# A change to a kernel

A Trainium2 kernel in Tile. Each change is traced through the code before it is run; then its result is given, and at the end why.

## The inputs

From the reference program:

~~~python
kernel_name = 'mk_adaln_d1_jaxref_r4_69b49a'
~~~

The reference program's inputs, by name, type and shape:

~~~text
L0_attn_out: float32 [4, 2048, 256]
L0_attn_Ww: float32 [256, 256]
L0_attn_Wr: float32 [256, 256]
L0_attn_decay: float32 [4]
L0_attn_log_alpha: float32 [4]
L0_ffn_w1_w: float32 [1024, 256]
L0_ffn_w1_s: float32 [1024]
L0_ffn_w2_w: float32 [1024, 256]
L0_ffn_w2_s: float32 [1024]
L0_ffn_h1_w: float32 [1024, 1024]
L0_ffn_h1_s: float32 [1024]
L0_ffn_h2_w: float32 [1024, 1024]
L0_ffn_h2_s: float32 [1024]
L0_ffn_w3_w: float32 [256, 1024]
L0_ffn_w3_s: float32 [256]
L0_c: float32 [4, 256]
L0_wmod: float32 [256, 1536]
~~~

## The kernel

This version passes the check below.

~~~python
from contextlib import ExitStack
import numpy as np
import concourse.bass as bass
import concourse.tile as tile
from concourse import mybir
from concourse._compat import with_exitstack
F32 = mybir.dt.float32
FR = mybir.dt.float32r
BF = mybir.dt.bfloat16
I32 = mybir.dt.int32
AF = mybir.ActivationFunctionType
ALU = mybir.AluOpType
AX = mybir.AxisListType
PSUM = bass.MemoryType.PSUM
DRAM = bass.MemoryType.DRAM
P = 128
C = 64
K = 32
IDENT, UNIT = 0, 128
KEPT = 128 + 8 * K
DIFF, STRICT, PROW, TAIL = (KEPT + n for n in (0, 64, 128, 192))
NCONST = KEPT + 193
def constants():
    i = np.arange(P)
    t = (i % C)[:, None]
    col = np.arange(C)[None, :]
    out = np.zeros((P, NCONST), np.float32)
    out[:, IDENT:IDENT + P] = np.eye(P)
    unit = np.zeros((P, 8, K), np.float32)
    for n in range(8):
        unit[i, n, 4 * n + i // K] = 1.0
    out[:, UNIT:UNIT + 8 * K] = unit.reshape(P, -1)
    out[:, DIFF:DIFF + C] = np.maximum(col - t, 0)
    out[:, STRICT:STRICT + C] = col > t
    out[:, PROW:PROW + C] = np.arange(C)
    out[:, TAIL] = C - 1 - i % C
    return out
def over(ap, dim, n):
    shape = list(ap.shape)
    shape.insert(dim, n)
    return ap.unsqueeze(dim).to_broadcast(shape)
@with_exitstack
def adaln_block_kernel(ctx: ExitStack, tc: tile.TileContext, x_in, ww, wr, decay, log_alpha, w1, w2, h1, h2, w3, scol,
                       s3, c_t, wmod, consts, out):
    nc = tc.nc
    B, T, D = x_in.shape
    H = decay.shape[0]
    HID = w1.shape[1]
    NK, NH = D // P, HID // P
    NS = T // C
    N = B * C
    EPS = 1e-5
    cp = ctx.enter_context(tc.tile_pool(name="const", bufs=1))
    ps2 = ctx.enter_context(tc.tile_pool(name="ps2", bufs=2, space=PSUM))
    ps1 = ctx.enter_context(tc.tile_pool(name="ps1", bufs=1, space=PSUM))
    pf = ctx.enter_context(tc.tile_pool(name="pf", bufs=3, space=PSUM))
    dp = ctx.enter_context(tc.tile_pool(name="dram", bufs=1, space=DRAM))
    kept = cp.tile([P, KEPT], F32, name="kept")
    ident = kept[:, IDENT:IDENT + P]
    unit = kept[:, UNIT:UNIT + 8 * K].rearrange("q (c i) -> q c i", i=K)
    wwT = cp.tile([P, NK, D], F32, name="wwT")
    wrT = cp.tile([P, NK, D], F32, name="wrT")
    sc = cp.tile([P, 4, NH], F32, name="sc")
    LT = cp.tile([P, 4, C], F32, name="LT")
    NLT = cp.tile([P, 4, C], F32, name="NLT")
    gpT = cp.tile([P, 2, C], F32, name="gpT")
    gtail = cp.tile([P, H], F32, name="gtail")
    gC = cp.tile([P, 2], F32, name="gC")
    mod = cp.tile([P, 4, 2, D], F32, name="mod")
    modT = cp.tile([P, 4, B], F32, name="modT")
    half = cp.tile([P, 8], F32, name="half")
    SA, CA, GA, GB = range(4)
    fw1 = cp.tile([P, NK, HID], FR, name="fw1")
    fw2 = cp.tile([P, NK, HID], FR, name="fw2")
    fh1 = cp.tile([P, NH, HID], FR, name="fh1")
    fh2 = cp.tile([P, NH, HID], FR, name="fh2")
    fw3 = cp.tile([P, NH, D], FR, name="fw3")
    flag = cp.tile([1, 1], I32, name="flag")
    ys = [cp.tile([P, 2, D], F32, name=f"y{n}") for n in range(4)]
    rks = [cp.tile([P, 2, D], F32, name=f"rk{n}") for n in range(2)]
    keys = cp.tile([P, 2, 2, 2, C + 1], F32, name="keys")
    v = cp.tile([P, 2, D], F32, name="v")
    rem = cp.tile([P, 2, D], F32, name="rem")
    rkg = cp.tile([P, 2, 2, 2, C], F32, name="rkg")
    hid = cp.tile([P, 2, D], F32, name="hid")
    wkgs = [cp.tile([P, 2, D], F32, name=f"wkg{n}") for n in range(2)]
    ITs = [cp.tile([P, 8, C], F32, name=f"IT{n}") for n in range(2)]
    NMTs = [cp.tile([P, 8, C], F32, name=f"NMT{n}") for n in range(2)]
    E = cp.tile([P, 8, C], F32, name="E")
    S = cp.tile([P, 2, 4, C], F32, name="S")
    U = cp.tile([P, K, K], F32, name="U")
    Z = cp.tile([P, 8, K], F32, name="Z")
    Dm = cp.tile([P, 8, K], F32, name="Dm")
    d1 = dp.tile([4, 8, K, K], F32, name="d1")
    d2 = dp.tile([K, 4, 8, K], F32, name="d2")
    nc.vector.memset(half, -0.5)
    nc.gpsimd.memset(keys, 0.0)
    nc.gpsimd.memset(S, 0.0)
    nc.gpsimd.memset(E, 0.0)
    nc.gpsimd.memset(wkgs[0], 0.0)
    ap = ctx.enter_context(tc.tile_pool(name="att", bufs=1))
    st = ctx.enter_context(tc.tile_pool(name="stats", bufs=2))
    mark = {}
    def after(name):
        return tc.issue_after(mark[name])
    def move(out, in_):
        mark["moved"] = nc.sync.dma_start(out=out, in_=in_).ins
    def flat(t):
        return t.rearrange("q n d -> q (n d)")
    def heads(t):
        return t.rearrange("q n (a d) -> q (n a) d", d=C)
    def load(s):
        for b in range(2):
            move(out=ys[s % 4][C * b:C * b + C],
                              in_=x_in[b::2, s * C:(s + 1) * C, :].rearrange("q t d -> t q d"))
    def moments(x):
        mv = st.tile([P, 2, 2], F32, tag="mv", name="mv")
        for n in range(2):
            bs = st.tile([P, 6], F32, tag="bs", name="bs")
            nc.vector.bn_stats(bs, x[:, n, :])
            nc.vector.bn_aggr(mv[:, n, :], bs)
        rs = st.tile([P, 2], F32, tag="rs", name="rs")
        nc.vector.tensor_scalar(rs, mv[:, :, 1], EPS, None, ALU.add)
        nc.gpsimd.tensor_tensor(rs, rs, half[:, 0:2], ALU.pow)
        return mv, rs
    def local_norms(s):
        x, rk = ys[s % 4], rks[s % 2]
        mv, rs = moments(x)
        for n in range(2):
            nc.vector.scalar_tensor_tensor(hid[:, n, :], x[:, n, :], mv[:, n, 0:1], mod[:, CA, n, :],
                                           ALU.subtract, ALU.mult)
            nc.vector.scalar_tensor_tensor(hid[:, n, :], hid[:, n, :], rs[:, n:n + 1], mod[:, SA, n, :],
                                           ALU.mult, ALU.add)
        sq = ap.tile([P, 2, D], F32, tag="tmp", name="sq")
        nc.scalar.activation(sq, hid, AF.Square)
        rn = st.tile([P, 8], F32, tag="rn", name="rn")
        nc.vector.tensor_reduce(rn, heads(sq), AX.X, ALU.add)
        mark["norms"] = nc.vector.tensor_scalar(rn, rn, 1e-24, None, ALU.max).ins
        nc.gpsimd.tensor_tensor(rn, rn, half, ALU.pow)
        nc.gpsimd.tensor_tensor(heads(rk), heads(hid), over(rn, 2, C), ALU.mult)
    def local_residual(s, h=None):
        x, h = ys[s % 4], hid if h is None else h
        t = ap.tile([P, 2, D], F32, tag="tmp", name="gh")
        nc.gpsimd.tensor_tensor(t, h, mod[:, GA], ALU.mult)
        nc.gpsimd.tensor_tensor(x, x, t, ALU.add)
    def local_keys(s, first=False):
        rk, wkg = rks[s % 2], wkgs[s % 2]
        tp = ps2.tile([P, 2, 2, 2, P], F32, tag="a2", name="tp")
        for a, src in enumerate((hid, rk)):
            for p in range(2):
                for n in range(2):
                    nc.tensor.transpose(tp[:, a, p, n, :], src[:, n, p * P:(p + 1) * P], ident)
        hT = ap.tile([P, 2, 2, P], F32, tag="hT", name="hT")
        nc.scalar.copy(hT, tp[:, 0])
        k4 = keys.rearrange("q p n b t -> q (p n b) t")
        if s > 0:
            nc.vector.tensor_copy(k4[:, :, 0:1], k4[:, :, C:C + 1])
        nc.scalar.copy(k4[:, :, 1:C + 1], tp[:, 1].rearrange("q p n (b t) -> q (p n b) t", t=C))
        nc.gpsimd.tensor_tensor(rkg.rearrange("q p n b t -> q p (n b) t"),
                                keys.rearrange("q p n b t -> q p (n b) t")[:, :, :, 1:C + 1], over(gpT, 2, 4), ALU.mult)
        for b in range(2):
            if s > 0:
                move(out=wkg[C * b:C * b + 1], in_=rks[(s - 1) % 2][C * b + C - 1:C * b + C])
            move(out=wkg[C * b + 1:C * b + C], in_=rk[C * b:C * b + C - 1])
        mark["keys"] = nc.gpsimd.tensor_tensor(wkg.rearrange("q n (a d) -> q n a d", d=C), wkg.rearrange("q n (a d) -> q n a d", d=C),
                                over(over(gtail, 1, 2), 3, C), ALU.mult).ins
        if not first:
            local_residual(s)
        return hT
    def local_values(s, hT):
        vp = ps1.tile([P, 2, D], F32, tag="a1", name="vp")
        for n in range(2):
            for k in range(NK):
                nc.tensor.matmul(vp[:, n, :], lhsT=hT[:, k, n, :], rhs=wwT[:, k, :], start=k == 0, stop=k == NK - 1)
        nc.scalar.copy(v, vp)
    def local_keys_values(s):
        local_values(s, local_keys(s))
    def local_grams(s):
        IT, NMT = ITs[s % 2], NMTs[s % 2]
        G = ps2.tile([P, 2, 2, 256], F32, tag="a2", name="G")
        for p in range(2):
            for n in range(2):
                for h in range(2):
                    r = slice(C * h, C * h + C)
                    for b in range(2):
                        mark["grams"] = nc.tensor.matmul(G[C * b:C * b + C, h, p, n * (C + 1):(n + 1) * (C + 1)],
                                         lhsT=keys[r, p, n, b, 0:C], rhs=keys[r, p, n, b, :], start=True, stop=True).ins
        g4 = G.rearrange("q h p m -> q (h p) m")[:, :, 0:2 * (C + 1)].rearrange("q a (n t) -> q a n t", t=C + 1)
        nc.vector.tensor_tensor(NMT.rearrange("q (a n) t -> q a n t", n=2), g4[:, :, :, 0:C], over(NLT, 2, 2), ALU.mult)
        mark["masked"] = nc.vector.tensor_tensor(IT.rearrange("q (a n) t -> q a n t", n=2), g4[:, :, :, 1:C + 1], over(LT, 2, 2),
                                ALU.mult).ins
        for b in range(2):
            for k in range(2):
                r = slice(C * b + K * k, C * b + K * k + K)
                move(out=d1[2 * b + k].rearrange("u j i -> j u i"), in_=NMT[r, :, K * k:K * k + K])
        for g in range(4):
            move(out=U[K * g:K * g + K], in_=d1.rearrange("x u j i -> (x u) j i"))
        nc.gpsimd.tensor_scalar(Z, unit, 1.0, None, ALU.mult)
    def local_inverse(s, j0, j1):
        for j in range(j0, j1):
            n, w = j // 4 + 1, K - 1 - j
            t = ap.tile([P, 8, K], F32, tag="zt", name="zt")
            nc.vector.tensor_tensor(t[:, 0:n, 0:w], Z[:, 0:n, j:j + 1].to_broadcast([P, n, w]),
                                    over(U[:, j, j + 1:K], 1, n), ALU.mult)
            mark["inverse"] = nc.vector.tensor_tensor(Z[:, 0:n, j + 1:K], Z[:, 0:n, j + 1:K], t[:, 0:n, 0:w],
                                                      ALU.add).ins
    def local_blocks(s):
        dst = d2.rearrange("(c g) x u i -> g (x u) c i", g=4)
        for g in range(4):
            move(out=dst[g], in_=Z[K * g:K * g + K])
        for b in range(2):
            for k in range(2):
                r = slice(C * b + K * k, C * b + K * k + K)
                move(out=E[r, :, K * k:K * k + K], in_=d2[:, 2 * b + k])
        nc.vector.transpose(Dm, E[:, :, 0:K])
    def local_merge1(s):
        NMT = NMTs[s % 2]
        yp = ps1.tile([P, 8, K], F32, tag="a1", name="yp")
        for u in range(8):
            for b in range(2):
                a = C * b
                nc.tensor.matmul(yp[a + K:a + C, u, :], lhsT=NMT[a:a + K, u, K:C], rhs=Dm[a:a + K, u, :],
                                 start=True, stop=True)
        Y = ap.tile([P, 8, K], F32, tag="Y", name="Y")
        for b in range(2):
            r = slice(C * b + K, C * b + C)
            nc.scalar.copy(Y[r], yp[r])
        return Y
    def local_merge2(s, Y):
        ep = ps1.tile([P, 8, K], F32, tag="a1", name="ep")
        for u in range(8):
            for b in range(2):
                a = C * b
                nc.tensor.matmul(ep[a:a + K, u, :], lhsT=Y[a + K:a + C, u, :], rhs=E[a + K:a + C, u, K:C],
                                 start=True, stop=True)
        for b in range(2):
            r = slice(C * b, C * b + K)
            nc.scalar.copy(E[r, :, K:C], ep[r])
    UNITS = [(p, n, h, b) for p in range(2) for n in range(2) for h in range(2) for b in range(2)]
    def at(p, h):
        return slice(P * p + C * h, P * p + C * h + C)
    def rec_state(s):
        R = ps2.tile([P, 2, 512], F32, tag="a2", name="R")
        O = ps2.tile([P, 2, 512], F32, tag="a2", name="O")
        for p, n, h, b in UNITS:
            r, m = slice(C * h, C * h + C), (2 * n + p) * C
            nc.tensor.matmul(R[C * b:C * b + C, h, m:m + C], lhsT=keys[r, p, n, b, 0:C], rhs=S[r, b, 2 * p + n, :],
                             start=True, stop=True)
        for p, n, h, b in UNITS:
            r, m = slice(C * h, C * h + C), (2 * p + n) * C
            nc.tensor.matmul(O[r, b, m:m + C], lhsT=S[r, b, 2 * p + n, :], rhs=rkg[r, p, n, b, :],
                             start=p == 0 and n == 0, stop=False, skip_group_check=True)
        by = "q n (p h e) -> q h (n p) e"
        nc.vector.tensor_tensor(rem.rearrange(by, p=2, h=2), v.rearrange(by, p=2, h=2),
                                R[:, :, 0:256].rearrange("q h (m e) -> q h m e", e=C), ALU.subtract)
        return rem, O
    def rec_values(s, r):
        V = ps1.tile([P, 2, D], F32, tag="a1", name="V")
        for p, n, h, b in UNITS:
            q, u = slice(C * b, C * b + C), 4 * h + 2 * p + n
            nc.tensor.matmul(V[q, n, at(p, h)], lhsT=E[q, u, :], rhs=r[q, n, at(p, h)], start=True, stop=True)
        vn = ap.tile([P, 2, D], F32, tag="vn", name="vn")
        nc.scalar.copy(vn, V)
        return vn
    def rec_update(s, vn, O):
        wkg, IT = wkgs[s % 2], ITs[s % 2]
        first = O is None
        if first:
            O = ps2.tile([P, 2, 512], F32, tag="a2", name="O")
        for p, n, h, b in UNITS:
            q, u, m = slice(C * b, C * b + C), 4 * h + 2 * p + n, (2 * p + n) * C
            nc.tensor.matmul(O[C * h:C * h + C, b, m:m + C], lhsT=vn[q, n, at(p, h)], rhs=IT[q, u, :],
                             start=first and p == 0 and n == 0, stop=True, skip_group_check=True)
        SS = ps2.tile([P, 2, 512], F32, tag="a2", name="SS")
        for p, n, h, b in UNITS:
            q, m = slice(C * b, C * b + C), (2 * p + n) * C
            nc.tensor.matmul(SS[C * h:C * h + C, b, m:m + C], lhsT=wkg[q, n, at(p, h)], rhs=vn[q, n, at(p, h)],
                             start=True, stop=True)
        oT = ap.tile([P, 4, 2, C], F32, tag="oT", name="oT")
        nc.scalar.copy(oT.rearrange("q m b t -> q b m t"), O[:, :, 0:256].rearrange("q b (m t) -> q b m t", t=C))
        for p in range(2):
            m = slice(2 * p, 2 * p + 2)
            nc.vector.scalar_tensor_tensor(S[:, :, m, :].rearrange("q b m e -> q b (m e)"),
                                           S[:, :, m, :].rearrange("q b m e -> q b (m e)"), gC[:, p:p + 1],
                                           SS[:, :, p * P:(p + 1) * P], ALU.mult, ALU.add)
        return oT
    def rec_out(s, oT):
        y = ys[s % 4]
        ap_ = ps1.tile([P, 2, D], F32, tag="a1", name="ap_")
        for n in range(2):
            for p in range(2):
                nc.tensor.matmul(ap_[:, n, :], lhsT=oT[:, 2 * p + n].rearrange("q b t -> q (b t)"), rhs=wrT[:, p, :],
                                 start=p == 0, stop=p == 1)
        t = ap.tile([P, 2, D], F32, tag="tmp", name="ga")
        nc.vector.tensor_tensor(t, ap_, mod[:, GA], ALU.mult)
        nc.gpsimd.tensor_tensor(y, y, t, ALU.add)
    def split(to, a, eng=None):
        nc.scalar.copy(to[0], a)
        (eng or nc.vector).tensor_tensor(to[1], a, to[0].bitcast(F32), ALU.subtract)
    def ffn_norm(s, xn=None):
        y = ys[s % 4]
        mv, rs = moments(y)
        xn = ap.tile([P, 2, D], F32, tag="vn", name="xn") if xn is None else xn
        for n in range(2):
            nc.vector.tensor_scalar(xn[:, n, :], y[:, n, :], mv[:, n, 0:1], rs[:, n:n + 1], ALU.subtract, ALU.mult)
        return xn
    def ffn_turn(s, xn, fp, exact):
        tp = ps1.tile([P, NK, 2, P], F32, tag="a1", name="tpf")
        for k in range(NK):
            for n in range(2):
                nc.tensor.transpose(tp[:, k, n, :], xn[:, n, k * P:(k + 1) * P], ident)
        hm = ap.tile([P, NK, B, C], F32, tag="hm", name="hm")
        for k in range(NK):
            for b in range(B):
                nc.scalar.activation(hm[:, k, b, :], tp[:, k, b // 2, C * (b % 2):C * (b % 2) + C], AF.Identity,
                                     bias=modT[:, k, b:b + 1], scale=modT[:, 2 + k, b:b + 1])
        hm = hm.rearrange("q k b t -> q k (b t)")
        if not exact:
            return hm.unsqueeze(1)
        hs = fp.tile([P, 2, NK, N], FR, tag="hs", name="hs", bufs=1)
        split([hs[:, 0], hs[:, 1]], hm)
        return hs
    class Ffn:
        def __init__(self, s, hs, fp, exact):
            self.s, self.a, self.fp, self.exact = s, hs, fp, exact
            self.parts = 2 if exact else 1
            self.next = None
        def weights(self, w, src, o, n):
            if self.exact:
                return w[:, :, o:o + n]
            t = self.fp.tile([P, src.shape[0] // P, n], F32, tag="w", name="w", bufs=3)
            move(out=t, in_=src[:, o:o + n].rearrange("(k p) o -> p k o", p=P))
            return t
        def acts(self, o):
            if o == 0:
                self.next = self.fp.tile([P, self.parts, NH, N], FR if self.exact else F32, tag="act", name="act")
            to = self.next[:, 0, o, :]
            if self.exact:
                to = self.fp.tile([P, N], F32, tag="raw", name="raw", bufs=3)
            return to
        def done(self, o, to, eng=None):
            if self.exact:
                split([self.next[:, 0, o, :], self.next[:, 1, o, :]], to, eng)
            if o == NH - 1:
                self.a = self.next
        def product(self, ps, w, lhs_is_w=True, at=None):
            k_n = w.shape[1]
            for k in range(k_n):
                for i in range(self.parts):
                    a = self.a[:, i, k, :] if at is None else self.a[:, i, k, at]
                    wk = w[:, k, :]
                    self.end = nc.tensor.matmul(
                        ps, lhsT=wk if lhs_is_w else a, rhs=a if lhs_is_w else wk,
                        start=k == 0 and i == 0, stop=k == k_n - 1 and i == self.parts - 1).ins
        def gated(self, o):
            ps = pf.tile([P, 2, N], F32, tag="f", name="ps1")
            for n, (w, src) in enumerate(((fw1, w1), (fw2, w2))):
                self.product(ps[:, n, :], self.weights(w, src, o * P, P))
            to = self.acts(o)
            sg = self.fp.tile([P, N], F32, tag="sg", name="sg", bufs=2)
            nc.scalar.activation(sg, ps[:, 0, :], AF.Silu, scale=sc[:, 0, o:o + 1])
            nc.vector.scalar_tensor_tensor(to, ps[:, 1, :], sc[:, 1, o:o + 1], sg, ALU.mult, ALU.mult)
            self.done(o, to, nc.gpsimd)
        def hidden(self, layer, o):
            w, src = ((fh1, h1), (fh2, h2))[layer]
            ps = pf.tile([P, 2, N], F32, tag="f", name="ps2")
            self.product(ps[:, 0, :], self.weights(w, src, o * P, P))
            to = self.acts(o)
            nc.scalar.activation(to, ps[:, 0, :], AF.Gelu, scale=sc[:, 2 + layer, o:o + 1])
            self.done(o, to)
        def last(self, n):
            if n == 0:
                self.ps = pf.tile([P, 2, D], F32, tag="f", name="ps3")
            for d in (0,) if self.exact else range(0, D, P):
                w = self.weights(fw3, w3, d, D if self.exact else P)
                self.product(self.ps[:, n, d:d + w.shape[2]], w, False, slice(n * P, n * P + P))
            y = ys[self.s % 4]
            end = self.s == NS - 1
            if n == 1 or end:
                m = slice(n, n + 1) if end else slice(0, 2)
                t = ap.tile([P, 2, D], F32, tag="hm", name="gb")
                nc.vector.tensor_tensor(t[:, m], self.ps[:, m], mod[:, GB, m], ALU.mult)
                (nc.vector if end else nc.gpsimd).tensor_tensor(y[:, m], y[:, m], t[:, m], ALU.add)
                for b in range(2):
                    rows = out[b::2, self.s * C:(self.s + 1) * C, :].rearrange("q t d -> t q d")
                    nc.sync.dma_start(out=rows[:, m], in_=y[C * b:C * b + C, m])
    with tc.tile_pool(name="setup", bufs=1) as su:
        cT = su.tile([P, NK, B], F32, name="cT")
        move(out=cT, in_=c_t.rearrange("(k p) b -> p k b", p=P))
        wmv = wmod.rearrange("(k p) o -> p k o", p=P)
        wm = [su.tile([P, NK, 2 * D], F32, tag="st", name="wm", bufs=8) for _ in range(3)]
        move(out=wm[0], in_=wmv[:, :, 0:2 * D])
        load(0)
        dec = su.tile([P, 2, H], F32, name="dec")
        move(out=dec[:, 0, :], in_=decay.partition_broadcast(P))
        move(out=kept, in_=consts[:, 0:KEPT])
        sk = su.tile([P, NCONST - KEPT], F32, name="sk")
        move(out=sk, in_=consts[:, KEPT:NCONST])
        def part(at, n):
            return sk[:, at - KEPT:at - KEPT + n]
        scT = su.tile([P, NK, B], F32, name="scT")
        nc.scalar.activation(scT, cT, AF.Silu)
        gam = su.tile([P, H], F32, name="gam")
        nc.scalar.activation(gam, dec[:, 0, :], AF.Sigmoid)
        lg = su.tile([P, H], F32, name="lg")
        nc.scalar.activation(lg, gam, AF.Ln)
        scb = su.tile([P, NK, B, C], F32, name="scb")
        nc.vector.tensor_copy(scb, over(scT, 3, C))
        def rows(n, k):
            return scb[:, k, 2 * n:2 * n + 2, :].rearrange("q b t -> q (b t)")
        for n in range(2):
            ps = pf.tile([P, 2, D], F32, tag="f", name="ps_mod")
            for k in range(NK):
                nc.tensor.matmul(ps, lhsT=rows(n, k), rhs=wm[0][:, k, :], start=k == 0, stop=k == NK - 1)
            nc.scalar.copy(mod[:, SA, n, :], ps[:, 0, :])
            nc.vector.tensor_scalar(mod[:, CA, n, :], ps[:, 1, :], 1.0, None, ALU.add)
        parts = []
        for to, of in ((fw1, w1), (fw2, w2), (fh1, h1), (fh2, h2), (fw3, w3)):
            src = of.rearrange("(k p) o -> p k o", p=P)
            per = 1024 // src.shape[2]
            parts += [(to[:, k:k + per, :], src[:, k:k + per, :]) for k in range(0, src.shape[1], per)]
        bad = pf.tile([1, 512], F32, tag="f", name="bad")
        ones = su.tile([P, 1], BF, name="ones")
        nc.vector.memset(ones, 1.0)
        staged, rounded = [], []
        def fetch(n):
            t = su.tile([P, 1024], F32, tag="st", name="st", bufs=8)
            staged.append(t)
            move(out=t.rearrange("q (k o) -> q k o", k=parts[n][0].shape[1]), in_=parts[n][1])
        def compare(n):
            got = parts[n][0].rearrange("q k o -> q (k o)")
            ne = su.tile([P, 1024], BF, tag="ne", name="ne", bufs=2)
            nc.vector.tensor_tensor(ne, staged[n], got.bitcast(F32), ALU.not_equal)
            for m in range(2):
                nc.tensor.matmul(bad, lhsT=ones, rhs=ne[:, 512 * m:512 * m + 512],
                                 start=n == 0 and m == 0, stop=n == len(parts) - 1 and m == 1)
        EARLY, FIRST, LATE = 3, 10, 18
        for n in range(EARLY):
            fetch(n)
        move(out=wwT, in_=ww.rearrange("(k p) o -> p k o", p=P))
        move(out=dec[:, 1, :], in_=log_alpha.partition_broadcast(P))
        for j in (1, 2):
            move(out=wm[j], in_=wmv[:, :, 2 * j * D:2 * (j + 1) * D])
        move(out=wrT, in_=wr.rearrange("(k p) o -> p k o", p=P))
        load(1)
        s3b = su.tile([P, D], F32, name="s3b")
        move(out=s3b, in_=s3.partition_broadcast(P))
        move(out=sc, in_=scol)
        for n in range(EARLY, FIRST):
            with after("moved"):
                fetch(n)
        lgc = su.tile([P, 2], F32, name="lgc")
        alc = su.tile([P, 2], F32, name="alc")
        for h in range(2):
            r = slice(C * h, C * h + C)
            nc.vector.tensor_copy(lgc[r, :], lg[r, :].rearrange("q (p h) -> q h p", h=2)[:, h, :])
        for p in range(2):
            nc.scalar.activation(gpT[:, p, :], part(PROW, C), AF.Exp, scale=lgc[:, p:p + 1])
            for h in range(2):
                head = 2 * p + h
                nc.scalar.activation(LT[:, 2 * h + p, :], part(DIFF, C), AF.Exp, scale=lg[:, head:head + 1])
        nc.scalar.activation(gtail, lg, AF.Exp, scale=part(TAIL, 1))
        nc.scalar.activation(gC, lgc, AF.Exp, scale=float(C))
        nc.vector.tensor_tensor(LT, LT, over(part(STRICT, C), 1, 4), ALU.mult)
        nc.vector.tensor_scalar(NLT, LT, -1.0, None, ALU.mult)
        local_norms(0)
        with after("moved"):
            hT = local_keys(0, True)
        with after("moved"):
            local_grams(0)
        for n in range(FIRST, LATE):
            with after("moved"):
                fetch(n)
        first = dict(mark)
        hid0 = ap.tile([P, 2, D], F32, tag="hm", name="hid0")
        nc.scalar.copy(hid0, hid)
        with tc.issue_after(first["masked"]):
            local_norms(1)
        local_inverse(0, 0, K - 1)
        first["inverse"] = mark["inverse"]
        with after("moved"):
            local_blocks(0)
        for n in range(LATE, len(parts)):
            with after("moved"):
                fetch(n)
        def held(*names):
            stack = ExitStack()
            for name in names:
                stack.enter_context(tc.issue_after(first[name]))
            return stack
        with held("grams"):
            local_values(0, hT)
        nc.scalar.copy(rem, v)
        for n in range(len(parts)):
            rounded.append(nc.scalar.copy(parts[n][0].rearrange("q k o -> q (k o)"), staged[n]))
            if n < 9:
                with tc.issue_after(first["norms"]):
                    compare(n)
        with held("inverse", "keys", "grams"):
            for h in range(2):
                r = slice(C * h, C * h + C)
                nc.vector.tensor_copy(alc[r, :], dec[r, 1, :].rearrange("q (p h) -> q h p", h=2)[:, h, :])
            nc.scalar.activation(alc, alc, AF.Exp)
            for j, to in ((2, GA), (5, GB)):
                for n in range(2):
                    ps = pf.tile([P, 2, D], F32, tag="f", name="ps_mod")
                    for k in range(NK):
                        nc.tensor.matmul(ps[:, 0, :], lhsT=rows(n, k), rhs=wm[j // 2][:, k, j % 2 * D:j % 2 * D + D],
                                         start=k == 0, stop=k == NK - 1)
                    raw = su.tile([P, D], F32, tag="raw", name="raw", bufs=4)
                    nc.scalar.copy(raw, ps[:, 0, :])
                    ab = su.tile([P, D], F32, tag="size", name="size", bufs=2)
                    nc.vector.scalar_tensor_tensor(ab, raw, -1.0, raw, ALU.mult, ALU.max)
                    nc.vector.tensor_scalar(ab, ab, 0.25, None, ALU.max)
                    nc.vector.tensor_scalar(raw, raw, 0.0, 2.0, ALU.is_ge, ALU.mult)
                    nc.vector.scalar_tensor_tensor(mod[:, to, n, :], raw, -1.0, ab, ALU.add, ALU.mult)
            nc.vector.tensor_tensor(mod[:, GB], mod[:, GB], over(s3b, 1, 2), ALU.mult)
            psT = ps1.tile([P, 512], F32, tag="a1", name="ps_modT")
            for n in range(4):
                for k in range(NK):
                    at_ = 3 * D + n * P
                    nc.tensor.matmul(psT[:, n * B:n * B + B], lhsT=wm[at_ // (2 * D)][:, k, at_ % (2 * D):at_ % (2 * D) + P],
                                     rhs=scT[:, k, :], start=k == 0, stop=k == NK - 1)
            nc.vector.tensor_copy(modT[:, 0:2, :], psT[:, 0:2 * B])
            nc.vector.tensor_scalar(modT[:, 2:4, :], psT[:, 2 * B:4 * B], 1.0, None, ALU.add)
            for p in range(2):
                nc.vector.tensor_scalar(wrT[:, p, :], wrT[:, p, :], alc[:, p:p + 1], None, ALU.mult)
            local_residual(0, hid0)
        local_values(1, local_keys(1))
        with held("inverse"):
            for n in range(9, len(parts)):
                compare(n)
        some = su.tile([1, 1], F32, name="some")
        nc.vector.tensor_reduce(some, bad, AX.X, ALU.add)
        nc.vector.tensor_scalar(flag, some, 0.0, None, ALU.is_gt)
        Y = local_merge1(0)
        local_merge2(0, Y)
        vn = rec_values(0, rem)
        with held("inverse"):
            local_grams(1)
        rec_out(0, rec_update(0, vn, None))
        ffn_norm(0, rks[0])
    val = nc.values_load(flag, min_val=0, max_val=1)
    INV = 3
    def steps(exact):
        with tc.tile_pool(name="ffn", bufs=2) as fp:
            hs = ffn_turn(0, rks[0], fp, exact)
            r, O = rec_state(1)
            local_inverse(1, 0, K - 1)
            local_blocks(1)
            load(2)
            local_norms(2)
            for s in range(NS):
                f = Ffn(s, hs, fp, exact)
                one, two, three = s + 1 < NS, s + 2 < NS, s + 3 < NS
                if three:
                    load(s + 3)
                f.gated(0)
                f.gated(1)
                if two:
                    with tc.issue_after(f.end):
                        hT = local_keys(s + 2)
                for q in range(2, NH):
                    f.gated(q)
                if two:
                    with tc.issue_after(f.end):
                        local_grams(s + 2)
                if one:
                    with tc.issue_after(f.end):
                        Y = local_merge1(s + 1)
                j = 0
                for q in range(16):
                    with tc.issue_after(f.end):
                        if one:
                            if q == 2:
                                local_merge2(s + 1, Y)
                            if q == 3:
                                vn = rec_values(s + 1, r)
                            if q == 5:
                                oT = rec_update(s + 1, vn, O)
                            if q == 7:
                                rec_out(s + 1, oT)
                            if q == 9:
                                xn = ffn_norm(s + 1)
                            if q == 11:
                                hs = ffn_turn(s + 1, xn, fp, exact)
                        if two:
                            if q == 8:
                                local_values(s + 2, hT)
                        if three:
                            if q == 12:
                                local_norms(s + 3)
                    f.hidden(q // 8, q % 8)
                    if two and q >= INV:
                        local_inverse(s + 2, j, min(j + 2, K - 1))
                        j = min(j + 2, K - 1)
                if two:
                    local_inverse(s + 2, j, K - 1)
                    local_blocks(s + 2)
                    with tc.issue_after(f.end):
                        r, O = rec_state(s + 2)
                f.last(0)
                f.last(1)
    with tc.If(val == 0) as cmp:
        steps(True)
    with cmp.Else():
        steps(False)
def kernel(**inputs):
    import concourse.bacc as _bacc
    from concourse.bass_utils import run_bass_kernel_spmd as _run
    g = {k: np.asarray(v) for k, v in inputs.items()}
    scales = np.stack([g[f"L0_ffn_{k}_s"].reshape(-1, P) for k in ("w1", "w2", "h1", "h2")])
    given = {
        "x": g["L0_attn_out"], "ww": g["L0_attn_Ww"].T, "wr": g["L0_attn_Wr"].T, "decay": g["L0_attn_decay"],
        "log_alpha": g["L0_attn_log_alpha"], "w1": g["L0_ffn_w1_w"].T, "w2": g["L0_ffn_w2_w"].T,
        "h1": g["L0_ffn_h1_w"].T, "h2": g["L0_ffn_h2_w"].T, "w3": g["L0_ffn_w3_w"].T,
        "scol": scales.transpose(2, 0, 1), "s3": g["L0_ffn_w3_s"], "c_t": g["L0_c"].T, "wmod": g["L0_wmod"],
        "consts": constants(),
    }
    nc = _bacc.Bacc("TRN2", target_bir_lowering=False, num_devices=1)
    arrays, args = {}, []
    for name, a in given.items():
        a = np.ascontiguousarray(a)
        arrays[f"in_{name}_dram"] = a
        args.append(nc.dram_tensor(f"in_{name}_dram", a.shape, mybir.dt.from_np(a.dtype), kind="ExternalInput").ap())
    shape = g["L0_attn_out"].shape
    args.append(nc.dram_tensor("out_0_dram", shape, F32, kind="ExternalOutput").ap())
    with tile.TileContext(nc, schedule_with_timeline_sim=True) as tc:
        adaln_block_kernel(tc, *args)
    r = _run(nc, [arrays], core_ids=[0])
    return r.results[0]["out_0_dram"]
~~~

## The check

Each version is built for the chip and then run in the instruction-level simulator with its race detector on. The run must end, and the outputs must be finite and agree with the reference within bounds. A version can fail by a data race, a semaphore race, a deadlock, NaN or inf, wrong values, a read of memory that it has not written, or a refusal by the build. The simulator fills memory that was never written with NaN and refuses most reads of bytes that still belong to an earlier tile. Tile gives a tile its slot at its first write; tiles of one tag take their slots in the order in which the code first writes them, while other ready work may be reordered; a deadlock over slots is found when the kernel is built. The race detector takes semaphore waits and drains, with what follows from them, as order. Queue order serves between TensorE's matmuls and transposes, except in the row-tile case below; on another engine it does not order a compute instruction's write after an earlier compute instruction's read, whatever the distance. It also counts as data races, when nothing orders them, two engines on one PSUM bank and 32-partition quadrant, reads included; two matmuls from different row tiles of one tiling mode into one bank and quadrant; and two Pool instructions in which different Q7 cores both read or both write the same 16 partitions, the cores being counted from each operand's start partition. A wait on an engine's compute instruction covers its earlier compute instructions. Most reads of SBUF or PSUM bytes last written under another tensor's name are refused, padding included.

## Change 1, to the kernel above

~~~diff
--- before.py
+++ after.py
@@ -16,8 +16,8 @@
 P = 128
 C = 64
 K = 32
-IDENT, UNIT = 0, 128
-KEPT = 128 + 8 * K
+IDENT = 0
+KEPT = 128
 DIFF, STRICT, PROW, TAIL = (KEPT + n for n in (0, 64, 128, 192))
 NCONST = KEPT + 193
 def constants():
@@ -26,10 +26,6 @@
     col = np.arange(C)[None, :]
     out = np.zeros((P, NCONST), np.float32)
     out[:, IDENT:IDENT + P] = np.eye(P)
-    unit = np.zeros((P, 8, K), np.float32)
-    for n in range(8):
-        unit[i, n, 4 * n + i // K] = 1.0
-    out[:, UNIT:UNIT + 8 * K] = unit.reshape(P, -1)
     out[:, DIFF:DIFF + C] = np.maximum(col - t, 0)
     out[:, STRICT:STRICT + C] = col > t
     out[:, PROW:PROW + C] = np.arange(C)
@@ -57,9 +53,8 @@
     dp = ctx.enter_context(tc.tile_pool(name="dram", bufs=1, space=DRAM))
     kept = cp.tile([P, KEPT], F32, name="kept")
     ident = kept[:, IDENT:IDENT + P]
-    unit = kept[:, UNIT:UNIT + 8 * K].rearrange("q (c i) -> q c i", i=K)
     wwT = cp.tile([P, NK, D], F32, name="wwT")
-    wrT = cp.tile([P, NK, D], F32, name="wrT")
+    wrT = cp.tile([P, 2, NK, D], F32, name="wrT")
     sc = cp.tile([P, 4, NH], F32, name="sc")
     LT = cp.tile([P, 4, C], F32, name="LT")
     NLT = cp.tile([P, 4, C], F32, name="NLT")
@@ -151,7 +146,9 @@
                 for n in range(2):
                     nc.tensor.transpose(tp[:, a, p, n, :], src[:, n, p * P:(p + 1) * P], ident)
         hT = ap.tile([P, 2, 2, P], F32, tag="hT", name="hT")
-        nc.scalar.copy(hT, tp[:, 0])
+        nc.scalar.copy(hT[:, :, 0, :], tp[:, 0, :, 0, :])
+        nc.scalar.copy(hT[:, :, 1, :].rearrange("q p (b t) -> q p b t", t=C)[:, :, ::-1, :],
+                       tp[:, 0, :, 1, :].rearrange("q p (b t) -> q p b t", t=C))
         k4 = keys.rearrange("q p n b t -> q (p n b) t")
         if s > 0:
             nc.vector.tensor_copy(k4[:, :, 0:1], k4[:, :, C:C + 1])
@@ -195,7 +192,10 @@
                 move(out=d1[2 * b + k].rearrange("u j i -> j u i"), in_=NMT[r, :, K * k:K * k + K])
         for g in range(4):
             move(out=U[K * g:K * g + K], in_=d1.rearrange("x u j i -> (x u) j i"))
-        nc.gpsimd.tensor_scalar(Z, unit, 1.0, None, ALU.mult)
+        nc.gpsimd.memset(Z, 0.0)
+        diag = Z.rearrange("q c i -> q (c i)")
+        for g in range(4):
+            nc.gpsimd.memset(diag[K * g:K * g + K, g::K + 4], 1.0)
     def local_inverse(s, j0, j1):
         for j in range(j0, j1):
             n, w = j // 4 + 1, K - 1 - j
@@ -208,18 +208,23 @@
         dst = d2.rearrange("(c g) x u i -> g (x u) c i", g=4)
         for g in range(4):
             move(out=dst[g], in_=Z[K * g:K * g + K])
+        E4, D4 = (t.rearrange("q (a n) i -> q a n i", n=2) for t in (E, Dm))
         for b in range(2):
             for k in range(2):
-                r = slice(C * b + K * k, C * b + K * k + K)
-                move(out=E[r, :, K * k:K * k + K], in_=d2[:, 2 * b + k])
-        nc.vector.transpose(Dm, E[:, :, 0:K])
+                for n in range(2):
+                    r = slice(C * (b ^ n) + K * k, C * (b ^ n) + K * k + K)
+                    move(out=E4[r, :, n, K * k:K * k + K],
+                         in_=d2[:, 2 * b + k].rearrange("j (a n) i -> j a n i", n=2)[:, :, n, :])
+        nc.vector.transpose(D4[:, :, 0, :], E4[:, :, 0, 0:K])
+        for b in range(2):
+            nc.vector.transpose(D4[C * b:C * b + K, :, 1, :], E4[C * (1 - b):C * (1 - b) + K, :, 1, 0:K])
     def local_merge1(s):
         NMT = NMTs[s % 2]
         yp = ps1.tile([P, 8, K], F32, tag="a1", name="yp")
         for u in range(8):
             for b in range(2):
-                a = C * b
-                nc.tensor.matmul(yp[a + K:a + C, u, :], lhsT=NMT[a:a + K, u, K:C], rhs=Dm[a:a + K, u, :],
+                a, e = C * b, C * (b ^ u % 2)
+                nc.tensor.matmul(yp[e + K:e + C, u, :], lhsT=NMT[a:a + K, u, K:C], rhs=Dm[a:a + K, u, :],
                                  start=True, stop=True)
         Y = ap.tile([P, 8, K], F32, tag="Y", name="Y")
         for b in range(2):
@@ -236,48 +241,61 @@
         for b in range(2):
             r = slice(C * b, C * b + K)
             nc.scalar.copy(E[r, :, K:C], ep[r])
-    UNITS = [(p, n, h, b) for p in range(2) for n in range(2) for h in range(2) for b in range(2)]
+    BYROW = [(p, n, h, b) for p in range(2) for n in range(2) for h in range(2) for b in range(2)]
+    VALUES = [(p, n, h, b) for p in range(2) for h in range(2) for n in range(2) for b in range(2)]
+    OF_B = [[(p, n, h, b) for p in range(2) for n in range(2) for h in range(2)] for b in range(2)]
+    OF_N = [[(p, n, h, b) for p in range(2) for h in range(2) for b in range(2)] for n in range(2)]
     def at(p, h):
         return slice(P * p + C * h, P * p + C * h + C)
     def rec_state(s):
         R = ps2.tile([P, 2, 512], F32, tag="a2", name="R")
         O = ps2.tile([P, 2, 512], F32, tag="a2", name="O")
-        for p, n, h, b in UNITS:
-            r, m = slice(C * h, C * h + C), (2 * n + p) * C
-            nc.tensor.matmul(R[C * b:C * b + C, h, m:m + C], lhsT=keys[r, p, n, b, 0:C], rhs=S[r, b, 2 * p + n, :],
+        def outs(units):
+            for p, n, h, b in units:
+                r, o, m = slice(C * h, C * h + C), C * (h ^ n), (2 * p + n) * C
+                nc.tensor.matmul(O[o:o + C, b ^ n, m:m + C], lhsT=S[r, b, 2 * p + n, :], rhs=rkg[r, p, n, b, :],
+                                 start=p == 0 and b == 0, stop=False, skip_group_check=True)
+        outs(OF_B[0])
+        for p, n, h, b in BYROW:
+            r, o, m = slice(C * h, C * h + C), C * (b ^ n), (2 * n + p) * C
+            nc.tensor.matmul(R[o:o + C, h, m:m + C], lhsT=keys[r, p, n, b, 0:C], rhs=S[r, b, 2 * p + n, :],
                              start=True, stop=True)
-        for p, n, h, b in UNITS:
-            r, m = slice(C * h, C * h + C), (2 * p + n) * C
-            nc.tensor.matmul(O[r, b, m:m + C], lhsT=S[r, b, 2 * p + n, :], rhs=rkg[r, p, n, b, :],
-                             start=p == 0 and n == 0, stop=False, skip_group_check=True)
+        outs(OF_B[1])
         by = "q n (p h e) -> q h (n p) e"
         nc.vector.tensor_tensor(rem.rearrange(by, p=2, h=2), v.rearrange(by, p=2, h=2),
                                 R[:, :, 0:256].rearrange("q h (m e) -> q h m e", e=C), ALU.subtract)
         return rem, O
     def rec_values(s, r):
-        V = ps1.tile([P, 2, D], F32, tag="a1", name="V")
-        for p, n, h, b in UNITS:
-            q, u = slice(C * b, C * b + C), 4 * h + 2 * p + n
-            nc.tensor.matmul(V[q, n, at(p, h)], lhsT=E[q, u, :], rhs=r[q, n, at(p, h)], start=True, stop=True)
+        V = ps2.tile([P, 2, 512], F32, tag="a2", name="V")
+        for p, n, h, b in VALUES:
+            q, e, u = slice(C * b, C * b + C), C * (b ^ n), 4 * h + 2 * p + n
+            nc.tensor.matmul(V[q, n, at(p, h)], lhsT=E[e:e + C, u, :], rhs=r[e:e + C, n, at(p, h)], start=True, stop=True)
         vn = ap.tile([P, 2, D], F32, tag="vn", name="vn")
-        nc.scalar.copy(vn, V)
+        nc.scalar.copy(vn, V[:, :, 0:D])
         return vn
     def rec_update(s, vn, O):
         wkg, IT = wkgs[s % 2], ITs[s % 2]
         first = O is None
         if first:
             O = ps2.tile([P, 2, 512], F32, tag="a2", name="O")
-        for p, n, h, b in UNITS:
-            q, u, m = slice(C * b, C * b + C), 4 * h + 2 * p + n, (2 * p + n) * C
-            nc.tensor.matmul(O[C * h:C * h + C, b, m:m + C], lhsT=vn[q, n, at(p, h)], rhs=IT[q, u, :],
-                             start=first and p == 0 and n == 0, stop=True, skip_group_check=True)
+        def outs(units):
+            for p, n, h, b in units:
+                q, o, u, m = slice(C * b, C * b + C), C * (h ^ n), 4 * h + 2 * p + n, (2 * p + n) * C
+                nc.tensor.matmul(O[o:o + C, b ^ n, m:m + C], lhsT=vn[q, n, at(p, h)], rhs=IT[q, u, :],
+                                 start=first and p == 0 and n == 0, stop=True, skip_group_check=True)
+        outs(OF_N[0])
         SS = ps2.tile([P, 2, 512], F32, tag="a2", name="SS")
-        for p, n, h, b in UNITS:
+        for p, n, h, b in BYROW:
             q, m = slice(C * b, C * b + C), (2 * p + n) * C
             nc.tensor.matmul(SS[C * h:C * h + C, b, m:m + C], lhsT=wkg[q, n, at(p, h)], rhs=vn[q, n, at(p, h)],
                              start=True, stop=True)
+        outs(OF_N[1])
         oT = ap.tile([P, 4, 2, C], F32, tag="oT", name="oT")
-        nc.scalar.copy(oT.rearrange("q m b t -> q b m t"), O[:, :, 0:256].rearrange("q b (m t) -> q b m t", t=C))
+        o4 = O[:, :, 0:256].rearrange("q b (p n t) -> q p n b t", t=C, n=2)
+        t4 = oT.rearrange("q (p n) b t -> q p n b t", n=2)
+        read = nc.scalar.copy(t4[:, :, 1], o4[:, :, 1, ::-1]).ins
+        with tc.issue_after(read):
+            nc.scalar.copy(t4[:, :, 0], o4[:, :, 0])
         for p in range(2):
             m = slice(2 * p, 2 * p + 2)
             nc.vector.scalar_tensor_tensor(S[:, :, m, :].rearrange("q b m e -> q b (m e)"),
@@ -289,7 +307,7 @@
         ap_ = ps1.tile([P, 2, D], F32, tag="a1", name="ap_")
         for n in range(2):
             for p in range(2):
-                nc.tensor.matmul(ap_[:, n, :], lhsT=oT[:, 2 * p + n].rearrange("q b t -> q (b t)"), rhs=wrT[:, p, :],
+                nc.tensor.matmul(ap_[:, n, :], lhsT=oT[:, 2 * p + n].rearrange("q b t -> q (b t)"), rhs=wrT[:, n, p, :],
                                  start=p == 0, stop=p == 1)
         t = ap.tile([P, 2, D], F32, tag="tmp", name="ga")
         nc.vector.tensor_tensor(t, ap_, mod[:, GA], ALU.mult)
@@ -441,7 +459,9 @@
         move(out=dec[:, 1, :], in_=log_alpha.partition_broadcast(P))
         for j in (1, 2):
             move(out=wm[j], in_=wmv[:, :, 2 * j * D:2 * (j + 1) * D])
-        move(out=wrT, in_=wr.rearrange("(k p) o -> p k o", p=P))
+        move(out=wrT[:, 0], in_=wr.rearrange("(k p) o -> p k o", p=P))
+        for h in range(2):
+            move(out=wrT[C * (1 - h):C * (1 - h) + C, 1], in_=wr.rearrange("(k h p) o -> h p k o", h=2, p=C)[h])
         load(1)
         s3b = su.tile([P, D], F32, name="s3b")
         move(out=s3b, in_=s3.partition_broadcast(P))
@@ -450,7 +470,7 @@
             with after("moved"):
                 fetch(n)
         lgc = su.tile([P, 2], F32, name="lgc")
-        alc = su.tile([P, 2], F32, name="alc")
+        alc = su.tile([P, 2, 2], F32, name="alc")
         for h in range(2):
             r = slice(C * h, C * h + C)
             nc.vector.tensor_copy(lgc[r, :], lg[r, :].rearrange("q (p h) -> q h p", h=2)[:, h, :])
@@ -499,7 +519,8 @@
         with held("inverse", "keys", "grams"):
             for h in range(2):
                 r = slice(C * h, C * h + C)
-                nc.vector.tensor_copy(alc[r, :], dec[r, 1, :].rearrange("q (p h) -> q h p", h=2)[:, h, :])
+                for n in range(2):
+                    nc.vector.tensor_copy(alc[r, n, :], dec[r, 1, :].rearrange("q (p h) -> q h p", h=2)[:, h ^ n, :])
             nc.scalar.activation(alc, alc, AF.Exp)
             for j, to in ((2, GA), (5, GB)):
                 for n in range(2):
@@ -524,7 +545,8 @@
             nc.vector.tensor_copy(modT[:, 0:2, :], psT[:, 0:2 * B])
             nc.vector.tensor_scalar(modT[:, 2:4, :], psT[:, 2 * B:4 * B], 1.0, None, ALU.add)
             for p in range(2):
-                nc.vector.tensor_scalar(wrT[:, p, :], wrT[:, p, :], alc[:, p:p + 1], None, ALU.mult)
+                for n in range(2):
+                    nc.vector.tensor_scalar(wrT[:, n, p, :], wrT[:, n, p, :], alc[:, n, p:p + 1], None, ALU.mult)
             local_residual(0, hid0)
         local_values(1, local_keys(1))
         with held("inverse"):
~~~

### Trace

1. Hunks in order.
- `KEPT` becomes 128; `unit` leaves `constants` and `kept`.
- `wrT` gains an `n` axis, [P, 2, NK, D].
- `hT` copy split in two; the `n=1` half has `b` reversed.
- `Z` is set by five Pool memsets.
- `local_blocks`: `E` rows move to half `b ^ n`; three DVE transposes into `Dm`.
- `local_merge1`: output half `e = C * (b ^ u % 2)`.
- `UNITS` is replaced by four orders.
- `rec_state`: `O` goes to partitions `h ^ n`, bank `b ^ n`, `start=p == 0 and b == 0`; `R` goes to half `b ^ n`.
- `rec_values`: `V` moves to tag `a2`.
- `rec_update`: same `O` mapping, two `oT` copies.
- `rec_out`, `wrT` loads, `alc` and the scaling gain `n`.

2. `Z`. The old `unit[i, n, 4n + i//K]` has flat index 32n + 4n + g = 36n + g. The slice `g::K + 4` gives 36n + g for n = 0..7; for g = 3 the last is 255, inside 256. Values agree. Do the Pool memsets race? The full memset has core k writing partitions 16k..16k+15. The memset for g = 1 starts at partition 32, so counted from the operand's start, core 0 writes 32..47, which core 2 wrote in the full memset. They overlap in bytes of `Z`, so Tile tracks the write-after-write and orders them. The four diagonal memsets touch disjoint partitions, so no two write the same 16 partitions. Closed, provided Tile emits a same-engine wait.

3. Layout for `n=1`. `hT` columns are swapped in `b`, so `vp[:, 1, :]` and `v` hold batch b on half 1-b. `R[o:o+C]` with `o = C*(b^n)` matches, so `rem` is swapped for `n=1`. In setup `nc.scalar.copy(rem, v)` carries the same swap. `E4[r, :, n, ...]` uses half `b ^ n`, with u = 2a + n, matching `u = 4h + 2p + n`. `rec_values` reads `E[e:e+C]` and `r[e:e+C]` with the same e and writes `V[q]` unswapped, as `wkg` and `IT` expect.

4. `Dm` and merges. `NMT[a:a+K]` is unswapped, so `Dm` must be. For `n=1`, `D4[C*b : C*b+K]` takes `E4[C*(1-b) : +K]`, which holds batch b. Only rows `a:a+K` of `Dm` are read, and those are written for both n. The shifted transpose has one input, 32 partitions, start 64 to 0 or 0 to 64. `yp` lands on half e, `Y` follows, and `local_merge2` pairs `Y[a+K:a+C]` with `E[a+K:a+C]`, both swapped for odd u. Values agree.

5. `yp` is 8 × 32 × 4 = 1024 bytes, one bank. Writes in order:
- u=0, b=0: rows 0-31, output 32-63.
- u=0, b=1: rows 64-95, output 96-127.
- u=1, b=0: rows 0-31, output 96-127.
- u=1, b=1: rows 64-95, output 32-63.

Quadrant 3 is written from row tile 64 and, in the very next matmul, from row tile 0. Before the change each quadrant of `yp` had a single row tile. The Trainium skill, "PSUM — Partial Sum Buffer", states that two TensorE writes from different row tiles of one tiling mode into one bank and quadrant raise a collision, and that software must synchronise them. All sixteen are 32×32 tiles. The column ranges differ (u=0 and u=1), and under Tile two TensorE instructions get queue order only. No wait that orders u=0, b=1 before u=1, b=0 stands between them: a wait on the DVE for `D4[..., 1, :]` does not show the u=0, b=1 matmul complete, since that transpose did not wait for it. The check names this pair a data race. It occurs in setup at `Y = local_merge1(0)`.

6. Is anything met earlier? The matmuls of `local_grams` are unchanged: `G` is 2 × 2 × 256 × 4 = 4096 bytes, bank h takes row tile h. `local_values` uses full 128 rows. The reversed copy into `hT` uses step −1 over `b`, an element step of −64 inside the row, which stays in bounds. `local_merge1(0)` is the first mixed write.

7. `V`. Bank n, half b, row tile `b ^ n`: bank 0 half 0 takes row 0, bank 0 half 1 row 64, bank 1 half 0 row 64, bank 1 half 1 row 0. Each bank and quadrant has one row tile. `R`: bank h, row tile h, single. `SS`: bank b, row tile b, single.

8. `O` in `rec_state`. Row tile h, half `h ^ n`, bank `b ^ n`. Bank 0, half 0 receives n=0, h=0, b=0 (row 0) and n=1, h=1, b=1 (row 64). Two row tiles meet again, separated only by the sixteen `R` matmuls, which is queue order. In `rec_update`, row tile b, bank `b ^ n`: bank 0 receives n=0, b=0 (row 0) and n=1, b=1 (row 64), separated only by `SS`. For s=0, `SS` needs an `a2` slot: `V`, `O`, `SS` with two slots, so `SS` waits for `V`'s release after the `vn` copy, which precedes the `O` writes and gives no order between the two `outs` calls. A second race of the same class, later than step 5.

9. Start flags. `rec_state` with b=0, p=0: (n=0,h=0) clears bank 0 half 0, (0,1) bank 0 half 1, (1,0) bank 1 half 1, (1,1) bank 1 half 0. Each region is cleared once, first; later writes use disjoint columns and overwrite. In `rec_update` with `first`: p=0, n=0 covers both h and both b, all four regions. Accumulation is sound.

10. Slots of `a2`. In the loop `rec_state` takes `R`, `O` (first writes now `O` then `R`); `O` stays live to `rec_update`. The other slot serves `R`, `tp`, `G`, `V`, `SS` in turn, each released by its readers before the next. `V` is freed by the `vn` copy, which needs no `a2` slot. No cycle appears.

11. Output. For `n=1`, `O` has heads swapped in partitions and bank `1-b`; `o4[:, :, 1, ::-1]` undoes the bank. `wrT[C*(1-h):, 1]` holds head h, and `alc[r, n]` takes `h ^ n`: half h, n=1 holds head 1-h. They agree. Both `oT` copies are on ScalarE; the DVE reads `SS`, another tile. SBUF grows by NK·D·4 = 2 KiB and shrinks by 1 KiB.

12. Weighing. Values, flags and slots hold. The row-tile mix in `yp` is back to back and present on every schedule; the mixes in `O` follow. Less likely is a refusal over space or reversed patterns, or an order added by the builder that the printed lines do not show. The forecast is a data race, first at `local_merge1(0)`.

Verdict before the run: it fails with a data race (chance of passing: 30 in 100).

### Result

The version failed with a data race.

~~~text
PsumBankConflict: PSUM bank conflict (core 0): PE WRITE(yp_643) and the earlier PE WRITE(yp_643) both use PSUM bank 4, partitions 96-127, and nothing orders them: the earlier instruction is PE instruction #130 and engine PE is only synchronized with PE instructions through #120. PSUM collision: two Tensor Engine matmuls from different row tiles (stationary operands at SBUF partitions 64 and 0, tiling mode 32x32) write the same PSUM bank quadrant (partitions 96-127 and 96-127) without ordering. The PE array runs different row tiles of one tiling mode concurrently; on trn2 this is NRT error 1004 (PSUM_COLLISION) at 4 or more fp32 columns per matmul and silently wrong sums at 1-2 columns.
Prior Instruction I-645 :  PE Matmult out=[dt.float32@yp_643_set+24576:[[256, 32], [1, 32]]] in=[dt.float32@Dm_108_set+16384:[[256, 32], [1, 32]], dt.float32@NMT0_102_set+32800:[[512, 32], [1, 32]]] start_tensor_calc=True stop_tensor_calc=True tile_size=(32, 32) tile_position=(64, 96) 
Current Instruction I-646 :  PE Matmult out=[dt.float32@yp_643_set+24608:[[256, 32], [1, 32]]] in=[dt.float32@Dm_108_set+32:[[256, 32], [1, 32]], dt.float32@NMT0_102_set+96:[[512, 32], [1, 32]]] start_tensor_calc=True stop_tensor_calc=True tile_size=(32, 32) tile_position=(0, 96) 
~~~

## Trying a fix

Step 5 found it: I-645 at tile_position (64, 96) and I-646 at (0, 96) are its u=0, b=1 and u=1, b=0 writes of yp_643, bank 4, partitions 96-127. One bank per parity of `u` separates them; the `O` mixes of step 8 are mended too.

~~~diff
--- before.py
+++ after.py
@@ -221,14 +221,14 @@
     def local_merge1(s):
         NMT = NMTs[s % 2]
-        yp = ps1.tile([P, 8, K], F32, tag="a1", name="yp")
+        yp = ps2.tile([P, 2, 16, K], F32, tag="a2", name="yp")
         for u in range(8):
             for b in range(2):
                 a, e = C * b, C * (b ^ u % 2)
-                nc.tensor.matmul(yp[e + K:e + C, u, :], lhsT=NMT[a:a + K, u, K:C], rhs=Dm[a:a + K, u, :],
+                nc.tensor.matmul(yp[e + K:e + C, u % 2, u // 2, :], lhsT=NMT[a:a + K, u, K:C], rhs=Dm[a:a + K, u, :],
                                  start=True, stop=True)
         Y = ap.tile([P, 8, K], F32, tag="Y", name="Y")
         for b in range(2):
             r = slice(C * b + K, C * b + C)
-            nc.scalar.copy(Y[r], yp[r])
+            nc.scalar.copy(Y[r].rearrange("q (m n) i -> q n m i", n=2), yp[r, :, 0:4, :])
         return Y
     def local_merge2(s, Y):
@@ -245,5 +245,4 @@
     VALUES = [(p, n, h, b) for p in range(2) for h in range(2) for n in range(2) for b in range(2)]
     OF_B = [[(p, n, h, b) for p in range(2) for n in range(2) for h in range(2)] for b in range(2)]
-    OF_N = [[(p, n, h, b) for p in range(2) for h in range(2) for b in range(2)] for n in range(2)]
     def at(p, h):
         return slice(P * p + C * h, P * p + C * h + C)
@@ -253,6 +252,6 @@
         def outs(units):
             for p, n, h, b in units:
-                r, o, m = slice(C * h, C * h + C), C * (h ^ n), (2 * p + n) * C
-                nc.tensor.matmul(O[o:o + C, b ^ n, m:m + C], lhsT=S[r, b, 2 * p + n, :], rhs=rkg[r, p, n, b, :],
+                r, o, m = slice(C * h, C * h + C), C * (h ^ n), (2 * p + b) * C
+                nc.tensor.matmul(O[o:o + C, n, m:m + C], lhsT=S[r, b, 2 * p + n, :], rhs=rkg[r, p, n, b, :],
                                  start=p == 0 and b == 0, stop=False, skip_group_check=True)
         outs(OF_B[0])
@@ -281,8 +280,12 @@
         def outs(units):
             for p, n, h, b in units:
-                q, o, u, m = slice(C * b, C * b + C), C * (h ^ n), 4 * h + 2 * p + n, (2 * p + n) * C
-                nc.tensor.matmul(O[o:o + C, b ^ n, m:m + C], lhsT=vn[q, n, at(p, h)], rhs=IT[q, u, :],
-                                 start=first and p == 0 and n == 0, stop=True, skip_group_check=True)
-        outs(OF_N[0])
+                q, o, u, m = slice(C * b, C * b + C), C * (h ^ n), 4 * h + 2 * p + n, (2 * p + b) * C
+                nc.tensor.matmul(O[o:o + C, n, m:m + C], lhsT=vn[q, n, at(p, h)], rhs=IT[q, u, :],
+                                 start=first and p == 0 and b == 0, stop=True, skip_group_check=True)
+        oT = ap.tile([P, 4, 2, C], F32, tag="oT", name="oT")
+        o4 = O[:, :, 0:256].rearrange("q n (p b t) -> q b n p t", t=C, b=2)
+        t4 = oT.rearrange("q (p n) b t -> q b n p t", n=2)
+        outs(OF_B[0])
+        nc.scalar.copy(t4[:, 0], o4[:, 0])
         SS = ps2.tile([P, 2, 512], F32, tag="a2", name="SS")
         for p, n, h, b in BYROW:
@@ -290,11 +293,6 @@
             nc.tensor.matmul(SS[C * h:C * h + C, b, m:m + C], lhsT=wkg[q, n, at(p, h)], rhs=vn[q, n, at(p, h)],
                              start=True, stop=True)
-        outs(OF_N[1])
-        oT = ap.tile([P, 4, 2, C], F32, tag="oT", name="oT")
-        o4 = O[:, :, 0:256].rearrange("q b (p n t) -> q p n b t", t=C, n=2)
-        t4 = oT.rearrange("q (p n) b t -> q p n b t", n=2)
-        read = nc.scalar.copy(t4[:, :, 1], o4[:, :, 1, ::-1]).ins
-        with tc.issue_after(read):
-            nc.scalar.copy(t4[:, :, 0], o4[:, :, 0])
+        outs(OF_B[1])
+        nc.scalar.copy(t4[:, 1], o4[:, 1])
         for p in range(2):
             m = slice(2 * p, 2 * p + 2)
~~~

Each `yp` bank and quadrant now has one row tile. In `rec_state`, bank `n` fixes `h` in each half of `O`; in `rec_update`, the ScalarE copy of the finished b=0 columns stands between row tiles 0 and 64, since Tile orders engines by bank. Start flags still clear each region once. `yp` joins tag `a2`, taking the slot `G` frees, with no new bank. Risks: slot order there, or a race elsewhere that the first one hid. Chance of passing: 77 in 100.

The patched version passed the check.

The run confirms the patch; it was not run on a chip. It cures the fault: each `yp` bank and quadrant has one row tile. The same slip in `O` is mended by bank `n` and by the copy between the `rec_update` groups, though no run tested those hunks alone. Given up are bank `b ^ n`, grouping by `n` and overlap across that copy. "taking the slot `G` frees" fails at `s` = `NS` - 2, where `local_grams` is skipped.

## Why change 1 failed

The rule comes from the message and from the Trainium skill, "PSUM — Partial Sum Buffer": matmuls from different row tiles of one tiling mode must not write one bank and quadrant without synchronisation, and queue order is not enough. The original kernel wrote `yp[a + K:a + C, u, :]`, so the output half followed the operands' half and each quadrant had one row tile. With 32 columns per matmul, a chip would raise error 1004 when the two overlap (not run).

The trace in hindsight. Step 5 decided it and named the reported pair; `NMT0` makes `local_merge1(0)` likely.

Step 8 miscounts twice. "separated only by the sixteen `R` matmuls": for bank 0, half 0, the gap is 3 + 16 + 3 = 22 matmuls. "separated only by `SS`": for bank 0 the shortest gap is 1 + 16 + 1 = 18. The mix itself is real; whether it would be reported is not run, since the patch removed it together with the one in `yp`. Step 8 also lists only `V`, `O`, `SS` on `a2` for s=0 and leaves out `G`, which `local_grams(1)` writes between `V` and `O`: with `O` live, `SS` needs both `V` and `G` released.

Step 2 rested on a guess about a Pool wait. The patched version keeps those memsets and passes, which settles it for the checker. The failing result also settles part of step 12: no build refusal, and no hidden order between the pair.

To carry over. When a change moves a tiled matmul's output to other partitions or another bank, or its operands to other partitions, list for each PSUM bank and quadrant the row tiles that write it. Two row tiles of one tiling mode there need separate banks, separate quadrants, or a wait or an explicit drain that orders them.
